# A change to a kernel

A Trainium2 kernel in raw Bass. Each change is traced through the code before it is run; then its result is given, and at the end why.

## The inputs

From the reference program:

~~~python
kernel_name = 'mk_prb_d2_jaxref_r8_c8ced8'
~~~

The reference program's inputs, by name, type and shape:

~~~text
L0_attn_x: float32 [2, 512, 256]
L0_attn_Wq: float32 [256, 128]
L0_attn_Wk: float32 [256, 128]
L0_attn_Wkg1: float32 [256, 16]
L0_attn_Wkg2: float32 [16, 128]
L0_attn_bkg2: float32 [128]
L0_attn_Wv: float32 [256, 256]
L0_attn_Wg: float32 [256, 256]
L0_attn_bg: float32 [256]
L0_attn_Wo: float32 [256, 256]
L0_attn_ln1_w: float32 [256]
L0_attn_ln2_w: float32 [256]
L0_attn_W1: float32 [256, 704]
L0_attn_W3: float32 [256, 704]
L0_attn_W2: float32 [704, 256]
L0_ffn_w_gate_up: float32 [2048, 256]
L0_ffn_w_proj: float32 [256, 1024]
L1_attn_w_qkv: float32 [256, 768]
L1_attn_b_qkv: float32 [768]
L1_attn_w_out: float32 [256, 256]
L1_attn_b_out: float32 [256]
L1_ffn_Wq: float32 [256, 256]
L1_ffn_Wk: float32 [256, 256]
L1_ffn_Wv: float32 [256, 256]
L1_ffn_Wo: float32 [256, 256]
L1_ffn_w_ln1: float32 [256]
L1_ffn_w_ln2: float32 [256]
L1_ffn_Wr: float32 [8, 256]
L1_ffn_Wg: float32 [8, 512, 256]
L1_ffn_Wu: float32 [8, 512, 256]
L1_ffn_Wd: float32 [8, 256, 512]
~~~

## The kernel

This version passes the check below. Parts that the changes do not touch are left out, as marked.

~~~python
import math
import numpy as np
import concourse.bass as bass
from concourse import mybir
from concourse.alu_op_type import AluOpType as ALU
F32 = mybir.dt.float32
F32R = mybir.dt.float32r
BF16 = mybir.dt.bfloat16
I32 = mybir.dt.int32
U32 = mybir.dt.uint32
ACT = mybir.ActivationFunctionType
AX = mybir.AxisListType
P = 128
D = 256
KC = D // P
CH = 512
NC = 2
TPC = CH // P
NT = NC * TPC
H = 16
HD = D // H
KD = 8
FF_STEPS = 8
# ... lines 24 to 28 left out
EPS = 1e-5
EPS_F32 = float(np.finfo(np.float32).eps)
RSQRT_SEED = float(0x5F3759DF)
NEG = -1.0e30
# ... lines 33 to 39 stand in the diff
    out, at = [], 0
    for name, n in SEGMENTS:
# ... lines 42 to 46 left out
JOBS = jobs()
# ... lines 48 to 51 left out
NYS = 4
EARLY = 3
# ... lines 54 to 60 stand in the diff
    def tick(self, key):
        self.n += 1
        known = self.order.setdefault(key, self.n)
        assert known == self.n, (key, known, self.n)
        return self.sem, 1
    def upto(self, key):
        return self.sem, self.order.get(key, 1)
def build(nc, orders, w_pack, t_pack, c_pack, r_pack, e_pack, vec_pack, bias_pack, x_in, out):
    from contextlib import ExitStack
    ctx = ExitStack()
    with ctx:
        tallies = {}
        def tally(name):
            tallies[name] = Tally(ctx.enter_context(nc.semaphore(name)), orders.setdefault(name, {}))
            return tallies[name]
# ... lines 76 to 89 left out
        ident = sb("ident", [P], F32)
        rope = sb("rope", [TPC, 8], F32)
        iota8 = sb("iota8", [8], F32)
        one = sb("one", [2], F32)
        maskf = sb("maskf", [P], F32)
        identb = sb("identb", [P], BF16)
        maskb = sb("maskb", [P], BF16)
        vec = sb("vec", [16], F32)
        bias = sb("bias", [1280], F32)
        X = sb("X", [NT, D], F32)
        rows = sb("rows", [NT, ROW], F32)
        XN = rows[:, :, 0:D]
        xa_at = cursor[0]
        XA = sb("XA", [NT, D], F32)
        xt_at = cursor[0]
        XTh = sb("XTh", [KC, NC * CH], F32R)
        XTl = sb("XTl", [KC, NC * CH], F32R)
        x1_at = cursor[0]
        X1h = sb("X1h", [KC, NC * CH], F32R)
        X1l = sb("X1l", [KC, NC * CH], F32R)
        NSTG = 3
# ... lines 111 to 113 left out
        hm = sb("hm", [3, CH], F32)
# ... lines 115 to 117 left out
        mv = sb("mv", [TPC, 2], F32)
        small = sb("small", [12, 64], F32)
# ... lines 120 to 124 left out
        def plan(items, start):
            o, made = start, {}
            for name, shape, dt in items:
                made[name] = at(name, shape, dt, o)
                o += size(shape, dt)
                assert o <= limit, (name, o, limit)
            return made, o
# ... lines 132 to 135 left out
        m1, _ = plan([("w1h", [2, SWH], F32R), ("w1l", [2, SWH], F32R), ("w3h", [2, SWH], F32R),
                      ("w3l", [2, SWH], F32R)], ffw_at)
        qka_at = o
        m2, o = plan([("QT", [NC * CH], F32), ("KT", [NC * CH], F32), ("AT", [NC * CH], F32)], o)
        m3, _ = plan([("w2h", [6, D], F32R), ("w2l", [6, D], F32R)], qka_at)
# ... lines 141 to 144 left out
        o_w_at = proj_w_at + 15 * 1024
        m4, o = plan(names0 + [("sel", [4, P], F32R), ("selt", [15 * H], F32), ("KGh", [CH], F32R), ("KGl", [CH], F32R),
# ... lines 147 to 154 stand in the diff
        for s in range(2):
            q, o = plan([(f"Qs{s}", [H, CH], BF16), (f"Ks{s}", [H, CH], BF16)], slot_at[s])
            stacks.append((q[f"Qs{s}"], q[f"Ks{s}"]))
        qkv_w, _ = plan([("qkv0h", [2 * 768], F32R), ("qkv0l", [2 * 768], F32R), ("qkv1h", [2 * 768], F32R),
# ... lines 159 to 167 left out
        l1a, _ = plan([("P3", [2, 3, 4, CH], BF16)], o)
        l1c, o2 = plan([("qkt", [3, CH], F32), ("rr", [2, CH], F32), ("rt", [2, 4, 4, 8], F32), ("P3c", [4, CH], BF16)], mlp_at)
        p3x, _ = plan([("P3x", [2, 4, CH], BF16)], xa_at)
        wo_w, _ = plan([("wo0h", [512], F32R), ("wo0l", [512], F32R), ("wo1h", [512], F32R), ("wo1l", [512], F32R),
                        ("wrh", [256], F32R), ("wrl", [256], F32R)], x1_at)
# ... lines 173 to 176 left out
        def flat(t):
            a = t[:]
            return a if len(a.shape) == 2 else a.rearrange("p a b -> p (a b)")
        moe, _ = plan([("wall", [NE * EW], F32)], region + 4608)
        m, _ = plan([("xga", [XGA, ROW], F32)], region + 103424)
# ... lines 182 to 190 left out
        m, _ = plan([("yt", [2, NT, D], F32)], region + 4608)
        moe.update(m)
        m, _ = plan([("ys", [NYS, D], F32)], xa_at)
        moe.update(m)
        m, _ = plan([("A3h", [KC, CH], F32R), ("A3l", [KC, CH], F32R)], region + 4608)
# ... lines 196 to 214 left out
        Wh, Wl = {}, {}
# ... lines 216 to 225 left out
        banks = [ctx.enter_context(nc.psum_tensor(f"bank{i}", [P, CH], F32)) for i in range(8)]
        pieces = nc.dram_tensor("pieces", [4, 4, 3, P, CH], BF16).ap()
        results = nc.dram_tensor("results", [(2 * NT + BLOCKS) * P, D], F32).ap()
        sorted_rows = nc.dram_tensor("sorted_rows", [BLOCKS * P, ROW], F32).ap()
# ... lines 230 to 246 left out
        act_chain = tally("act_chain")
        pool_chain = tally("pool_chain")
# ... lines 249 to 254 stand in the diff
        dproj = tally("projection_taken")
        decay = tally("decay_ready")
# ... lines 257 to 264 stand in the diff
        qs = tally("gla_readout")
        red = tally("gla_reduced")
# ... lines 267 to 294 left out
        setup = tally("constants_cast")
# ... lines 296 to 316 left out
        FF = [s for c in range(NC) for s in steps_of(("ff", c))]
        SWS = [s for c in range(NC) for s in steps_of(("sw", c))]
        LAG = 2
# ... lines 320 to 322 left out
        def tile(u):
            a, c = branch(PN[u // TPC])
# ... lines 325 to 382 stand in the diff
            if later_w is not None:
                for k_ in (2 * (i - later_w), 2 * (i - later_w) + 1):
                    if 0 <= k_ < 6:
                        ORDER.append(("w", ("w1", "w3")[k_ // 3], k_ % 3))
# ... lines 387 to 427 left out
        after = {}
# ... lines 429 to 466 left out
        last = [x for k in sorted(after) if k >= N_HEADS for x in after[k]]
# ... lines 468 to 501 left out
        def stack(sp, n, half, j):
            h0, h1 = 8 * half, 8 * half + 8
            Q, K = stacks[n % 2]
            for dst, blk, (row, part, parts) in ((K, 2, STACK_K[j]), (Q, 0, STACK_Q[2 * j]), (Q, 0, STACK_Q[2 * j + 1])):
                src = pieces[n, blk + half, part:part + parts].rearrange("c (r h) t -> (c r) h t", h=8)
                sp.dma_start(dst[row:row + HD * parts, h0:h1, :], src).then_inc(s_stack[n % 2][half], 16)
        @block.sync
# ... lines 509 to 515 stand in the diff
                o += n
            sp.dma_start(vec[:], vec_pack).then_inc(s_const, 16)
            sp.dma_start(bias[:], bias_pack).then_inc(s_const, 16)
            sp.dma_start(X[:, TPC:NT, :], x_in[1].rearrange("(t p) d -> p t d", p=P)).then_inc(s_x[1], 16)
            def load(j):
                if j >= NSTG:
                    sp.wait_ge(*w_split.upto(j - NSTG))
                _n, _c, m, src = JOBS[j]
                sp.dma_start(stg[:, j % NSTG, 0:m], w_pack[:, src:src + m]).then_inc(s_stg[j % NSTG], 16)
# ... lines 525 to 531 stand in the diff
                sp.dma_start(L0["wf"][:, i % 2, :], t_pack[:, p * CH:(p + 1) * CH]).then_inc(s_wf[i % 2], 16)
            for j in range(n0, LAST_JOB["qkv0"] + 1):
# ... lines 534 to 614 left out
        def _(pe):
# ... lines 616 to 619 left out
            def claim(b, who, key):
                if b in held:
                    pe.wait_ge(*held[b][0].upto(held[b][1]))
                held[b] = (who, key)
            def transposes(b, rows, n=TPC):
                for t in range(n):
                    last = nc.tensor.transpose(banks[b][:, t * P:(t + 1) * P], rows(t), ident[:])
                return last
            def product(outap, terms, start=True, stop=True, **kw):
                n = len(terms)
                for i, (a, b_) in enumerate(terms):
                    last = nc.tensor.matmul(outap, a, b_, start=start and i == 0, stop=stop and i == n - 1, **kw)
                return last
            def feature(b, w, n, col, M, xh, xl, c):
                h_, l_ = wv(Wh[w], n), wv(Wl[w], n)
                cs = slice(c * CH, (c + 1) * CH)
# ... lines 636 to 640 left out
            def token(outap, w, n, col, N, xh, xl, t, **kw):
                h_, l_ = wv(Wh[w], n), wv(Wl[w], n)
                ts = slice(t * P, (t + 1) * P)
                terms = []
                for k in range(KC):
                    terms += [(xh[:, k, ts], h_[:, k, col:col + N]), (xh[:, k, ts], l_[:, k, col:col + N]),
                              (xl[:, k, ts], h_[:, k, col:col + N])]
                return product(outap, terms, **kw)
# ... lines 649 to 707 stand in the diff
                for b, gate, who in ((gb, True, sgr), (ub, False, hmr)):
                    claim(b, who, s)
                    key = ("gate" if gate else "up", s)
                    cs = slice(c * CH, (c + 1) * CH)
                    if kind == "ff":
                        if c == 0:
                            pe.wait_ge(*t_put.upto(m // 2 + (0 if gate else 4)))
                        col = (0 if gate else 1024) + m * P
# ... lines 716 to 719 left out
            def mlp_out(s, yb):
# ... lines 721 to 727 left out
                M = SW[m] if kind == "sw" else P
# ... lines 729 to 747 left out
                    last = nc.tensor.matmul(banks[4][:, t:t + 1], L0["acc"][:, c, t * P:(t + 1) * P], one[:, 0:1],
                                            start=t == 0, stop=True, skip_group_check=True)
# ... lines 750 to 768 left out
                nc.tensor.matmul(banks[d % 2][:], L0["sel"][:, v % 4, :], L0["VT"][:, d // 8 * 2 + v // 4, cs], start=True, stop=True)\
# ... lines 770 to 778 left out
                    last = nc.tensor.matmul(banks[2][32 * j:32 * j + 32, :], L0["selt"][:, o:o + 32], readout(i),
                                            start=g % 2 == 0, stop=g % 2 == 1, skip_group_check=True)
# ... lines 781 to 894 left out
            def block_out(i):
# ... lines 896 to 899 left out
                w0 = place_of[i] + 2 * KC * EI
                product(banks[b][:, 0:D], [(moe["hT"][:, i % 2, m * P:(m + 1) * P], wall[:, bass.ds(w0 + m * D, D)])
                                           for m in range(EI // P)])\
                    .then_inc(*mm.tick(("dn", i)))
# ... lines 904 to 910 stand in the diff
                    if it[1] == 0:
                        pe.wait_ge(*setup.upto("sel"))
# ... lines 913 to 1009 left out
                    nc.tensor.matmul(banks[7][:, 0:NE * NT], ones_m, L1["before"][:], start=False, stop=True,
                                     skip_group_check=True)
# ... lines 1012 to 1025 left out
        def _(act):
            def link(ins):
                ins.then_inc(*act_chain.tick(act_chain.n))
                act.wait_ge(*act_chain.upto(act_chain.n - 1))
            def high(dst, b, key, scale=None, M=P):
                act.wait_ge(*mm.upto(key))
                src = banks[b][0:M, :]
                if scale is None:
                    ins = nc.scalar.copy(dst, src)
                else:
                    ins = nc.scalar.activation(dst, src, ACT.Copy, scale=scale)
                ins.then_inc(*hi.tick(key))
            act.wait_ge(s_const, CONSTS)
            def project(c, j):
                cs = slice(c * CH, (c + 1) * CH)
# ... lines 1041 to 1068 stand in the diff
                act.wait_ge(*mm.upto(("gate", s)))
                if s >= 2:
                    act.wait_ge(*hmr.upto(s - 2))
                nc.scalar.activation(sg[0:M, s % 2, :], banks[gb][0:M, :], ACT.Silu).then_inc(*sgr.tick(s))
            def mlp_high(s):
                (kind, c), m, n = steps[s]
                M = SW[m] if kind == "sw" else P
# ... lines 1076 to 1114 left out
                    act.wait_ge(*mm.upto(("st", g, i_)))
                    nc.scalar.activation(pt[:, g % 4, lo_:lo_ + w], banks[b][:, 0:w], ACT.Exp).then_inc(*ex.tick((g, i_)))
# ... lines 1117 to 1128 stand in the diff
                    act.wait_ge(*dproj.upto(("z", it[1])))
                    link(nc.scalar.activation(hm[:, 1, :], hm[:, 0, :], ACT.Abs))
                    nc.scalar.activation(hm[:, 1, :], hm[:, 1, :], ACT.Exp, scale=-1.0).then_inc(*decay.tick(("e", it[1])))
                elif op == "e1":
                    act.wait_ge(*dproj.upto(("e1", it[1])))
                    nc.scalar.activation(hm[:, 1, :], hm[:, 1, :], ACT.Ln).then_inc(*decay.tick(("ln", it[1])))
                elif op == "sp":
                    c = it[1]
                    act.wait_ge(*dproj.upto(("sp", c)))
                    nc.scalar.activation(L0["AT"][:, c * CH:(c + 1) * CH], hm[:, 1, :], ACT.Exp, scale=-1.0 / 16)\
                        .then_inc(*decay.tick(("a", c)))
                elif op == "silug":
                    _, c, pr = it
                    act.wait_ge(*dproj.upto(("g", c, pr)))
                    v = XA[:, c * TPC + 2 * pr:c * TPC + 2 * pr + 2, :]
# ... lines 1144 to 1151 stand in the diff
                    mlp_high(it[1])
                elif op == "ot":
# ... lines 1154 to 1157 left out
                    nc.scalar.copy(L0["OT"][:, half, :], banks[2][:]).then_inc(*ot_copied.tick((c, half)))
# ... lines 1159 to 1161 left out
                elif op in ("got", "xat"):
                    _, c, k = it
                    high(X1h[:, k, c * CH:(c + 1) * CH], spare(c, k), (op, 0, c, k),
                         scale=None if op == "got" else vec[:, 2 + k:3 + k])
# ... lines 1166 to 1245 left out
        def _(dve):
            def tell(ins):
                ins.then_inc(*dve_chain.tick(dve_chain.n))
            def told():
                dve.wait_ge(*dve_chain.upto(dve_chain.n - 1))
            def link(ins):
                tell(ins)
                told()
            def rsqrt_guess(y_, v, n, tmp):
# ... lines 1255 to 1266 stand in the diff
            def stats(src, c):
                for t in range(TPC):
                    tell(nc.vector.bn_stats(st6[:, t, :], src[:, c * TPC + t, :]))
                told()
# ... lines 1271 to 1282 stand in the diff
                for v, dst, r in (rows if layer == 1 else rows[::-1]):
                    for t in range(TPC):
                        g = c * TPC + t
                        ins = nc.vector.tensor_scalar(dst[:, g, :], X[:, g, :], mv[:, t, 0:1], r[:, t:t + 1], ALU.subtract, ALU.mult)
                        if t < TPC - 1:
                            tell(ins)
                    ins.then_inc(*xn_ready.tick((layer, c, v)))
                for v in ("xt", "x1"):
                    dve.wait_ge(*xn_ready.upto((layer, c, v)))
            def low(dst, b, hi_t, key, scale=None):
                dve.wait_ge(*hi.upto(key))
                if scale is None:
                    ins = nc.vector.tensor_tensor(dst, banks[b][:], hi_t.bitcast(F32), ALU.subtract)
                else:
                    ins = nc.vector.scalar_tensor_tensor(dst, banks[b][:], scale, hi_t.bitcast(F32), ALU.mult, ALU.subtract)
                ins.then_inc(*lo.tick(key))
# ... lines 1299 to 1344 stand in the diff
                    if p < 8:
                        dst, n = L0["wgu"][:, :, 2 * p * P:(2 * p + 2) * P], 2 * P
# ... lines 1347 to 1353 stand in the diff
                M = SW[m] if kind == "sw" else P
                dve.wait_ge(*mm.upto(("up", s)))
# ... lines 1356 to 1368 left out
                nc.vector.tensor_scalar(v, banks[4][:, 0:TPC], 1.0 / 1024, EPS_F32, ALU.mult, ALU.add).then_inc(*dproj.tick(("ss", c)))
# ... lines 1370 to 1381 left out
                nc.vector.tensor_tensor(banks[i % 2][:], L0["KT"][:, c * CH:(c + 1) * CH], banks[i % 2][:], ALU.mult)\
# ... lines 1383 to 1573 left out
                nc.vector.tensor_tensor(before, upto_, both, ALU.subtract).then_inc(*mixed.tick("before"))
# ... lines 1575 to 1593 left out
                    tell(nc.vector.tensor_reduce(L1["slot"][:, j, :], L1["place"][:, j].rearrange("p e t -> p t e"), AX.X, ALU.add))
                told()
                nc.vector.tensor_copy(L1["slot_i"][:], L1["slot"][:]).then_inc(*placed.tick("rank"))
            def place_owners():
# ... lines 1598 to 1617 left out
                nc.vector.tensor_copy(small[:, 9, 0:1], w_rows[:, 0:1]).then_inc(*placed.tick("owner"))
            for it in ORDER:
# ... lines 1620 to 1643 stand in the diff
                    nc.vector.tensor_scalar(hm[:, 1, :], hm[:, 1, :], 1.0, None, ALU.add).then_inc(*dproj.tick(("e1", it[1])))
                elif op == "sp":
                    dve.wait_ge(*dproj.upto(("neg", it[1])))
                    dve.wait_ge(*decay.upto(("ln", it[1])))
                    nc.vector.tensor_tensor(hm[:, 1, :], hm[:, 1, :], hm[:, 2, :], ALU.add).then_inc(*dproj.tick(("sp", it[1])))
                elif op == "scan":
# ... lines 1650 to 1656 stand in the diff
                elif op == "ss":
                    ff_out(it[1])
# ... lines 1659 to 1664 left out
                elif op in ("got", "xat"):
                    _, c, k = it
                    cs = slice(c * CH, (c + 1) * CH)
                    low(X1l[:, k, cs], spare(c, k), X1h[:, k, cs], (op, 0, c, k),
                        scale=None if op == "got" else vec[:, 2 + k:3 + k])
# ... lines 1670 to 1774 left out
        def _(pool):
            def split_job(j):
# ... lines 1777 to 1779 left out
                src = stg[:, j % NSTG, 0:m]
                nc.gpsimd.tensor_scalar(h_, src, 1.0, 0.0, ALU.mult, ALU.add).then_inc(*pool_chain.tick(pool_chain.n))
                pool.wait_ge(*pool_chain.upto(pool_chain.n - 1))
                nc.gpsimd.tensor_tensor(l_, src, h_.bitcast(F32), ALU.subtract).then_inc(*w_split.tick(j))
            def seg(name):
# ... lines 1785 to 1792 stand in the diff
                if kind == "sw":
                    pool.wait_ge(*ahr.upto(s))
                    nc.gpsimd.tensor_tensor(al[0:M, s % 3, :], hm[0:M, s % 3, :], ah[0:M, s % 3, :].bitcast(F32),
                                            ALU.subtract).then_inc(*alr.tick(s))
                else:
                    pool.wait_ge(*sqr.upto(s))
                    if m == 0:
                        ins = nc.gpsimd.tensor_scalar(L0["acc"][:, c, :], L0["sq"][:, 0, :], 1.0, 0.0, ALU.mult, ALU.add)
                    else:
                        pool.wait_ge(*accr.upto(s - 1))
                        ins = nc.gpsimd.tensor_tensor(L0["acc"][:, c, :], L0["acc"][:, c, :], L0["sq"][:, 0, :], ALU.add)
# ... lines 1804 to 1811 left out
                nc.gpsimd.tensor_tensor(readout(i), L0["QT"][:, c * CH:(c + 1) * CH], L0["S"][:, i % 2, :],
                                        ALU.mult).then_inc(*qs.tick(i))
            def rotate(u):
# ... lines 1815 to 1818 left out
                for dst, src, w in ((rt[:, 0], qv[:, :, 0:4], wide(0, 4)), (rt[:, 1, :, 0:2], qv[:, :, 2:4], wide(4, 2)),
                                    (rt[:, 1, :, 2:4], qv[:, :, 0:2], wide(6, 2))):
                    nc.gpsimd.tensor_tensor(dst, src, w, ALU.mult).then_inc(*pool_chain.tick(pool_chain.n))
                pool.wait_ge(*pool_chain.upto(pool_chain.n - 1))
                nc.gpsimd.tensor_tensor(qv[:, :, 0:4], rt[:, 0], rt[:, 1], ALU.add).then_inc(*rotated.tick(("qkt", u)))
                pool.wait_ge(*rotated.upto(("qkt", u)))
# ... lines 1825 to 1831 stand in the diff
                elif op == "w":
                    if it[1] == "w2":
                        pool.wait_ge(*red.upto(N_GLA // 4 - 1))
                    elif it[1] in ("w1", "w3"):
                        pool.wait_ge(*y.upto(FF[-1]))
                    elif it[1] in ("wo0", "wo1", "wr"):
                        pool.wait_ge(*mm.upto(("v", N_TILES // 2 - 1)))
                    else:
                        pool.wait_ge(*mm.upto(("st", 3 * H - 1, 2)))
# ... lines 1841 to 1902 left out
def pack_inputs(inp):
    f = {k: np.asarray(v) for k, v in inp.items()}
    def rows(w, n=None):
        K, N = w.shape
# ... lines 1907 to 1930 left out
    pr = f["L0_ffn_w_proj"].reshape(2, P, 2, 4, P).transpose(4, 0, 2, 3, 1).reshape(P, -1)
    t_pack = np.concatenate([gu, pr], 1)
    vec = np.zeros((P, 16), np.float32)
# ... lines 1934 to 1941 left out
def constants(ln2):
    ident = np.eye(P, dtype=np.float32)
    r = np.arange(P)
    sel = (r[:, None, None] % 64 == (np.arange(4)[None, :, None] * H + (r // KD)[None, None, :])).astype(np.float32)
    selt = np.zeros((P, 15 * H), np.float32)
    selt[r, 7 * H + r // KD] = 1
    pos = (np.arange(TPC)[None, :] * P + r[:, None]).astype(np.float32)
    inv = (1.0 / np.float32(10000.0) ** (np.arange(0, 4, 2, dtype=np.float32) / 4)).astype(np.float32)
    ang = (pos[:, :, None] * inv).astype(np.float32)
    co, si = np.cos(ang), np.sin(ang)
    rope = np.concatenate([co, co, -si, si], 2).astype(np.float32)
# ... lines 1953 to 1959 stand in the diff
             "blocks": np.broadcast_to(np.arange(BLOCKS), (P, BLOCKS)), "ln2": np.broadcast_to(ln2, (P, D))}
    r_pack = np.concatenate([route[n] for n, _ in ROUTE], 1).astype(np.float32)
    return c_pack, r_pack
def kernel(**inputs):
    import concourse.bacc as _bacc
    from concourse.bass_utils import run_bass_kernel_spmd as _run
    w_pack, t_pack, e_pack, vec, bias = pack_inputs(inputs)
# ... lines 1967 to 1982 left out
~~~

## The check

Each version is built for the chip and then run in the instruction-level simulator with its race detector on. The run must end, and the outputs must be finite and agree with the reference within bounds. A version can fail by a data race, a semaphore race, a deadlock, NaN or inf, wrong values, a read of memory that it has not written, or a refusal by the build. The simulator fills memory that was never written with NaN and refuses most reads of bytes that still belong to an earlier tile.

## Change 1, to the kernel above

~~~diff
--- before.py
+++ after.py
@@ -33,7 +33,7 @@
 STACK_Q = [(0, 0, 1), (16, 0, 1), (32, 0, 1), (48, 1, 1), (64, 1, 1), (80, 2, 1)]
 STACK_K = [(0, 0, 3), (48, 0, 2), (80, 0, 1)]
 STG = 512
-SEGMENTS = [("kg1", 2 * P), ("q", 2 * P), ("k", 2 * P), ("v", 2 * D), ("g", 2 * D), ("kg2", P), ("o", 2 * D),
+SEGMENTS = [("kg1", 2 * P), ("q", 2 * P), ("k", 2 * P), ("kg2", P), ("v", 2 * D), ("g", 2 * D), ("o", 2 * D),
             ("w1", 2 * SWH), ("w3", 2 * SWH), ("w2", 6 * D), ("qkv1", 2 * 768), ("qkv0", 2 * 768),
             ("wo1", 2 * D), ("wr", 2 * P), ("wo0", 2 * D)]
 def jobs():
@@ -54,7 +54,7 @@
 XGA = 11
 XG_PARTS = [(0, NC * CH // P), (NC * CH // P, NC * CH // P + XGA), (NC * CH // P + XGA, BLOCKS)]
 ROUTE = [("tri", P), ("ones", P), ("carry", NE * NT), ("blocks", BLOCKS), ("ln2", D)]
-CONST = [("ident", P), ("sel", 4 * P), ("selt", 15 * H), ("rope", TPC * 8), ("iota", 8), ("one", 2), ("mask", P), ("grp", 3 * P)]
+CONST = [("ident", P), ("sel", 4 * P), ("selt", 15 * H), ("rope", TPC * 8), ("iota", 8), ("one", 2), ("mask", P), ("grp", 2 * P)]
 class Tally:
     def __init__(self, sem, order):
         self.sem, self.order, self.n = sem, order, 0
@@ -147,8 +147,8 @@
                       ("sq", [1, CH], F32), ("acc", [2, CH], F32)], o)
         m5, o1 = plan([("OT", [2, CH], F32), ("otok", [TPC, D], F32), ("cen", [TPC, D], F32)], proj_w_at)
         assert o1 <= o_w_at
-        m6, o2 = plan([("wf", [2, CH], F32), ("ab", [2, CH], BF16), ("sgn", [2, CH], BF16), ("scl", [2, CH], BF16),
-                       ("tern", [2, CH], BF16), ("over", [2, CH], BF16), ("grp", [3, P], BF16)], o)
+        m6, o2 = plan([("wf", [2, CH], F32), ("ab", [4, CH], BF16), ("sgn", [4, CH], BF16), ("scl", [2, CH], BF16),
+                       ("tern", [2, CH], BF16), ("over", [2, CH], BF16), ("grp", [2, P], BF16)], o)
         L0 = {**r0, **m0, **m1, **m2, **m3, **m4, **m5, **m6}
         slot_at = [region + 50176, region]
         stacks = []
@@ -249,6 +249,8 @@
         mm = tally("products_done")
         w_split = tally("weights_split")
         xn_ready = tally("normed_ready")
+        factors = tally("norm_factors")
+        xn_pool = tally("normed_by_gpsimd")
         hi = tally("high_parts")
         lo = tally("low_parts")
         proj = tally("projection_copied")
@@ -257,8 +259,8 @@
         sgl = tally("silu_g_ready")
         t_abs = tally("ternary_abs")
         t_scl = tally("ternary_scale")
-        t_sgn = tally("ternary_signs_kept")
-        t_over = tally("ternary_excess")
+        t_sgn = tally("ternary_digits")
+        t_over = tally("ternary_difference")
         t_put = tally("ternary_stored")
         ug = tally("gla_update")
         sc = tally("gla_state")
@@ -325,58 +327,64 @@
             return a, c, c * TPC + u % TPC
         PIECES = [0, 4, 8, 10, 1, 5, 2, 6, 9, 11, 3, 7]
         N_GLA = NC * H
-        V_BANK, G_BANK = 4, 6
-        def x_bank(v, k):
-            return k if v == "xt" else (2, 4)[k]
+        def x_bank(c, v, k):
+            if c == 0:
+                return (2 if v == "x1" else 6) + k
+            return 4 + k if v == "x1" else 3
+        def p_bank(c, j):
+            return ((0, 1, 2, 4, 5, 6, 7, 3), (4, 5, 5, 4, 5, 4, 5, 4))[c][j]
         VALUE = [0, 2, 4, 6, 1, 3, 5, 7]
         def readout(i):
             return L0["QS"][:, i % 8, :] if i % 8 < 2 else QSX[:, i % 8 - 2, :]
-        ff_slot = {2 + int(1.5 * s): s for s in FF}
+        ff_slot = {6 + int(1.5 * s): s for s in FF}
         later = {10: [("ot", 0, 0)], 18: [("ot", 0, 1)], 34: [("ot", 1, 1)]}
         GN = [("otok", 0, 0), ("otok", 0, 1), ("gn", 0, 0), ("gn", 0, 1), ("gn", 0, 2), ("got", 0, 0), ("got", 0, 1),
               ("wo", 0, 0), ("wo", 0, 1), ("rms", 0, 0), ("xat", 0, 0), ("xat", 0, 1)]
         for x, at_ in zip(GN, [19, 20, 21, 24, 24, 25, 26, 27, 28, 30, 32, 33]):
             later.setdefault(at_, []).append(x)
         later.setdefault(26, []).append(("ot", 1, 0))
-        def stages(slot, *which):
-            return [("tern", PIECES[slot], w) for w in which] if slot < len(PIECES) else []
+        def tern(slot, stage):
+            return [("tern", PIECES[slot], stage)] if 0 <= slot < len(PIECES) else []
         def begin(slot):
-            return [("ternA", PIECES[slot])] if slot < len(PIECES) else []
-        T_AHEAD = 3
+            return [("ternA", PIECES[slot])] if 0 <= slot < len(PIECES) else []
+        AHEAD = 0
         pj = lambda c, *js: [("proj", c, j) for j in js]
-        ORDER = [("norm", 0, 0), ("norm", 0, 1), ("tr", 0), ("norm", 1, 0), ("norm", 1, 1), ("cast",)] + pj(0, 0, 1, 2, 3, 4, 5, 6, 7)
-        ORDER += [("tr", 1)] + begin(0) + [("z", 0)] + pj(1, 0) + stages(0, 0) + pj(1, 1, 2) + [("e1", 0)] + stages(0, 1) + begin(1)
-        ORDER += pj(1, 3) + stages(0, 2) + pj(1, 4) + stages(0, 3) + [("sp", 0)] + stages(1, 0) + pj(1, 5) + begin(2) + stages(1, 1)
-        ORDER += pj(1, 6) + stages(1, 2) + pj(1, 7) + [("z", 1)] + stages(1, 3) + stages(2, 0) + [("e1", 1)] + stages(2, 1, 2, 3)
-        later[0] = [("sp", 1)]
+        low_at = lambda c, *js: [("low", c, j) for j in js]
+        tr = lambda c, v, *ks: [("tr", c, v, k) for k in ks]
+        ORDER = [("norm", 0, 0), ("norm", 0, 1)] + tr(0, "x1", 0, 1) + [("norm", 1, "stat")] + pj(0, 0) + [("cast",)] + pj(0, 1, 2, 7)
+        ORDER += [("z", 0), ("norm", 1, "guess")] + pj(0, 3) + [("e1", 0), ("norm", 1, "newton")] + low_at(0, 3) + pj(0, 4)
+        ORDER += [("sp", 0)] + low_at(0, 4) + [("norm", 1, 1)] + pj(0, 5, 6) + begin(0)
+        second = {0: tr(1, "x1", 0, 1) + low_at(0, 5), 1: pj(1, 0, 1) + low_at(0, 6), 2: pj(1, 7) + [("z", 1)] + pj(1, 2),
+                  3: pj(1, 3) + [("e1", 1)] + tr(0, "xt", 0), 4: low_at(1, 3) + [("sp", 1)] + pj(1, 4) + tr(0, "xt", 1),
+                  5: low_at(1, 4) + pj(1, 5, 6) + low_at(1, 5, 6), 15: tr(1, "xt", 0), 16: tr(1, "xt", 1)}
         for c in range(NC):
             for pr in range(2):
-                later[2 + 2 * c + pr] = [("silug", c, pr)]
+                later.setdefault(6 + 2 * c + pr, []).append(("silug", c, pr))
         last_in = later_w = None
         for i in range(N_GLA + 4):
-            p = i + T_AHEAD
-            ORDER += begin(p) + stages(p, 0)
+            p = i + AHEAD
+            ORDER += tern(p - 2, 2)
             for op, stage in (("rep", 0), ("upd", 1)):
                 if 0 <= i - stage < N_GLA:
                     ORDER.append((op, i - stage))
-            ORDER += stages(p, 1)
+            ORDER += tern(p - 1, 1)
             for op, stage in (("scan", 1), ("read", 2)):
                 if 0 <= i - stage < N_GLA:
                     ORDER.append((op, i - stage))
-            ORDER += stages(p, 2)
             if last_in is not None:
                 ORDER.append(("hm", last_in))
                 last_in = None
+            ORDER += second.get(i, [])
             if 0 <= i - 3 < N_GLA and (i - 3) % 4 == 3:
                 ORDER.append(("red", (i - 3) // 4))
-            ORDER += stages(p, 3)
             if i in ff_slot:
                 last_in = ff_slot[i]
                 ORDER.append(("in", last_in))
-                if last_in >= LAG:
-                    ORDER.append(("out", last_in - LAG))
-                    if (last_in - LAG) % FF_STEPS == FF_STEPS - 1:
-                        ORDER.append(("ss", (last_in - LAG) // FF_STEPS))
+            ORDER += tern(p, 0) + begin(p + 1)
+            if i in ff_slot and last_in >= LAG:
+                ORDER.append(("out", last_in - LAG))
+                if (last_in - LAG) % FF_STEPS == FF_STEPS - 1:
+                    ORDER.append(("ss", (last_in - LAG) // FF_STEPS))
             if i - 1 in ff_slot and ff_slot[i - 1] == FF[-1]:
                 ORDER += [("out", s) for s in FF[-LAG:]] + [("ss", NC - 1)]
                 later_w = i + 1
@@ -509,7 +517,7 @@
         def _(sp):
             sp.dma_start(X[:, 0:TPC, :], x_in[0].rearrange("(t p) d -> p t d", p=P)).then_inc(s_x[0], 16)
             o = 0
-            for (name, n), t in zip(CONST, (ident, L0["wf"], L0["selt"], rope, iota8, one, maskf, L0["acc"])):
+            for (name, n), t in zip(CONST, (ident, L0["acc"], L0["selt"], rope, iota8, one, maskf, L0["sq"])):
                 src = c_pack[:, o:o + n]
                 dst = flat(t)[:, 0:n]
                 sp.dma_start(dst, src).then_inc(s_const, 16)
@@ -525,7 +533,6 @@
             n0 = LAST_JOB["o"] + 1
             for j in range(n0):
                 load(j)
-            sp.wait_ge(*setup.upto("sel"))
             for i, p in enumerate(PIECES):
                 if i >= 2:
                     sp.wait_ge(*t_abs.upto((PIECES[i - 2], 1)))
@@ -649,59 +656,53 @@
             def wait_w(name):
                 pe.wait_ge(*w_split.upto(LAST_JOB[name]))
             pe.wait_ge(s_const, CONSTS)
-            def rows_to_features(c):
-                for v, src in (("x1", XA), ("xt", XN)):
-                    pe.wait_ge(*xn_ready.upto((0, c, v)))
-                    for k in range(KC):
-                        b = x_bank(v, k)
-                        key = (v, 0, c, k)
-                        claim(b, lo, key)
-                        transposes(b, lambda t: src[:, c * TPC + t, k * P:(k + 1) * P]).then_inc(*mm.tick(key))
+            def rows_to_features(c, v, k):
+                src = XA if v == "x1" else XN
+                pe.wait_ge(*(xn_pool if c else xn_ready).upto((0, c, v)))
+                b, key = x_bank(c, v, k), (v, 0, c, k)
+                claim(b, lo, key)
+                transposes(b, lambda t: src[:, c * TPC + t, k * P:(k + 1) * P]).then_inc(*mm.tick(key))
             def project(c, j):
                 if j == 0:
                     for k in range(KC):
                         pe.wait_ge(*lo.upto(("x1", 0, c, k)))
+                b = p_bank(c, j)
                 if j < 5:
-                    b, w, n, col, who, key = [(0, "kg1", P, 0, lo, ("kg", 0, c)), (1, "q", P, 0, proj, ("q", c)),
-                                              (2, "k", P, 0, dproj, ("k", c)), (V_BANK, "v", D, 0, lo, ("v", 0, c, 0, 1)),
-                                              (V_BANK + 1, "v", D, P, lo, ("v", 0, c, 1, 1))][j]
+                    w, n, col, who, key = [("kg1", P, 0, lo, ("kg", 0, c)), ("q", P, 0, proj, ("q", c)), ("k", P, 0, dproj, ("k", c)),
+                                           ("v", D, 0, lo, ("v", 0, c, 0, 1)), ("v", D, P, lo, ("v", 0, c, 1, 1))][j]
                     wait_w(w)
                     claim(b, who, key)
                     feature(b, w, n, col, P, X1h, X1l, c).then_inc(*mm.tick(key[0:4]))
                 elif j < 7:
                     pr = j - 5
                     wait_w("g")
-                    claim(G_BANK + pr, dproj, ("g", c, pr))
+                    claim(b, dproj, ("g", c, pr))
                     for i in range(2):
-                        last = token(banks[G_BANK + pr][:, i * D:(i + 1) * D], "g", D, 0, D, X1h, X1l, c * TPC + 2 * pr + i)
+                        last = token(banks[b][:, i * D:(i + 1) * D], "g", D, 0, D, X1h, X1l, c * TPC + 2 * pr + i)
                     last.then_inc(*mm.tick(("g", c, pr)))
                 else:
                     wait_w("kg2")
                     pe.wait_ge(*lo.upto(("kg", 0, c)))
-                    claim(0, dproj, ("z", c))
-                    product(banks[0][:], [(Wh["kg2"][:], L0["KGh"][:]), (Wh["kg2"][:], L0["KGl"][:]),
+                    claim(b, dproj, ("z", c))
+                    product(banks[b][:], [(Wh["kg2"][:], L0["KGh"][:]), (Wh["kg2"][:], L0["KGl"][:]),
                                           (Wl["kg2"][:], L0["KGh"][:])]).then_inc(*mm.tick(("z", c)))
             def ternary(p, stage):
-                i = PIECES.index(p) % 2
-                ab, scl, over = L0["ab"][:, i, :], L0["scl"][:, i, :], L0["over"][:, i, :]
-                same_group, minus_half, minus = (L0["grp"][:, j, :] for j in range(3))
-                kw = dict(skip_group_check=True)
+                i = PIECES.index(p)
+                ab, scl, over = L0["ab"][:, i % 4, :], L0["scl"][:, i % 2, :], L0["over"][:, i % 2, :]
+                same_group, minus_half = L0["grp"][:, 0, :], L0["grp"][:, 1, :]
+                claim(3, (t_scl, t_sgn, t_put)[stage], p)
                 if stage == 0:
                     pe.wait_ge(*t_abs.upto((p, 0)))
                     pe.wait_ge(*setup.upto("grp"))
-                    claim(3, t_put, p)
-                    last = nc.tensor.matmul(banks[3][:], same_group, ab, start=True, stop=True, **kw)
+                    last = nc.tensor.matmul(banks[3][:], same_group, ab, start=True, stop=True)
                 elif stage == 1:
                     pe.wait_ge(*t_scl.upto(p))
-                    nc.tensor.matmul(banks[3][:], identb[:], ab, start=True, stop=False, **kw)
-                    last = nc.tensor.matmul(banks[3][:], minus_half, scl, start=False, stop=True, **kw)
-                elif stage == 2:
-                    pe.wait_ge(*t_sgn.upto(p))
-                    last = nc.tensor.matmul(banks[3][:], minus_half, scl, start=False, stop=True, **kw)
+                    nc.tensor.matmul(banks[3][:], identb[:], ab, start=True, stop=False)
+                    last = nc.tensor.matmul(banks[3][:], minus_half, scl, start=False, stop=True)
                 else:
                     pe.wait_ge(*t_over.upto(p))
-                    nc.tensor.matmul(banks[3][:], identb[:], ab, start=True, stop=False, **kw)
-                    last = nc.tensor.matmul(banks[3][:], minus, over, start=False, stop=True, **kw)
+                    nc.tensor.matmul(banks[3][:], identb[:], ab, start=True, stop=False)
+                    last = nc.tensor.matmul(banks[3][:], identb[:], over, start=False, stop=True)
                 last.then_inc(*mm.tick(("tern", p, stage)))
             def mlp_in(s, gb, ub):
                 (kind, c), m, n = steps[s]
@@ -904,7 +905,7 @@
             for it in ORDER:
                 op = it[0]
                 if op == "tr":
-                    rows_to_features(it[1])
+                    rows_to_features(*it[1:])
                 elif op == "proj":
                     project(it[1], it[2])
                 elif op == "rep":
@@ -1041,28 +1042,26 @@
                 if j == 0:
                     if c == 1:
                         act.wait_ge(*mm.upto(("z", 0)))
-                    high(L0["KGh"][:], 0, ("kg", 0, c))
+                    high(L0["KGh"][:], p_bank(c, 0), ("kg", 0, c))
                 elif j == 1:
                     act.wait_ge(*mm.upto(("q", c)))
-                    nc.scalar.copy(L0["QT"][:, cs], banks[1][:]).then_inc(*proj.tick(("q", c)))
+                    nc.scalar.copy(L0["QT"][:, cs], banks[p_bank(c, 1)][:]).then_inc(*proj.tick(("q", c)))
                 elif j in (3, 4):
                     value_high(c, j - 3)
             def value_high(c, h2):
                 cs = slice(c * CH, (c + 1) * CH)
                 act.wait_ge(*mm.upto(("v", 0, c, h2)))
                 for s in range(2):
-                    nc.scalar.copy(L0["VT"][0:64, 2 * h2 + s, cs], banks[V_BANK + h2][64 * s:64 * s + 64, :])\
+                    nc.scalar.copy(L0["VT"][0:64, 2 * h2 + s, cs], banks[p_bank(c, 3 + h2)][64 * s:64 * s + 64, :])\
                         .then_inc(*hi.tick(("v", 0, c, h2, s)))
             def absolute(p):
                 i = PIECES.index(p)
                 act.wait_ge(s_wf[i % 2], 16 * (i // 2 + 1))
-                if i >= 2:
-                    act.wait_ge(*t_put.upto(PIECES[i - 2]))
-                nc.scalar.activation(L0["ab"][:, i % 2, :], L0["wf"][:, i % 2, :], ACT.Abs).then_inc(*t_abs.tick((p, 0)))
-                nc.scalar.activation(L0["sgn"][:, i % 2, :], L0["wf"][:, i % 2, :], ACT.Sign).then_inc(*t_abs.tick((p, 1)))
-            def excess(p):
-                act.wait_ge(*mm.upto(("tern", p, 2)))
-                nc.scalar.copy(L0["over"][:, PIECES.index(p) % 2, :], banks[3][:]).then_inc(*t_over.tick(p))
+                if i >= 4:
+                    act.wait_ge(*mm.upto(("tern", PIECES[i - 4], 2)))
+                    act.wait_ge(*t_sgn.upto(PIECES[i - 4]))
+                nc.scalar.activation(L0["ab"][:, i % 4, :], L0["wf"][:, i % 2, :], ACT.Abs).then_inc(*t_abs.tick((p, 0)))
+                nc.scalar.activation(L0["sgn"][:, i % 4, :], L0["wf"][:, i % 2, :], ACT.Sign).then_inc(*t_abs.tick((p, 1)))
             def mlp_gate(s, gb):
                 (kind, c), m, n = steps[s]
                 M = SW[m] if kind == "sw" else P
@@ -1117,12 +1116,12 @@
             for it in ORDER:
                 op = it[0]
                 if op == "tr":
-                    c = it[1]
+                    _, c, v, k = it
                     cs = slice(c * CH, (c + 1) * CH)
-                    for k in range(KC):
-                        high(X1h[:, k, cs], x_bank("x1", k), ("x1", 0, c, k), scale=vec[:, k:k + 1])
-                    for k in range(KC):
-                        high(XTh[:, k, cs], x_bank("xt", k), ("xt", 0, c, k))
+                    if v == "x1":
+                        high(X1h[:, k, cs], x_bank(c, v, k), ("x1", 0, c, k), scale=vec[:, k:k + 1])
+                    else:
+                        high(XTh[:, k, cs], x_bank(c, v, k), ("xt", 0, c, k))
                 elif op == "proj":
                     project(it[1], it[2])
                 elif op == "z":
@@ -1144,8 +1143,6 @@
                     nc.scalar.activation(v, v, ACT.Silu).then_inc(*sgl.tick((c, pr)))
                 elif op == "ternA":
                     absolute(it[1])
-                elif op == "tern" and it[2] == 2:
-                    excess(it[1])
                 elif op == "in":
                     mlp_gate(it[1], mlp_banks(it[1])[0])
                 elif op == "hm":
@@ -1255,12 +1252,13 @@
                 t_ = small[:, tmp, 0:n]
                 link(nc.vector.tensor_single_scalar(t_.bitcast(I32), v.bitcast(I32), 1, ALU.logical_shift_right))
                 link(nc.vector.tensor_scalar(y_.bitcast(I32), t_.bitcast(I32), -1.0, RSQRT_SEED, ALU.mult, ALU.add))
-            def newton(y_, v, n, tmp, times):
+            def newton(y_, v, n, tmp, times, told_by=None):
                 t_ = small[:, tmp, 0:n]
-                for _ in range(times):
+                for i in range(times):
                     link(nc.vector.scalar_tensor_tensor(t_, y_, -0.5, v, ALU.mult, ALU.mult))
                     link(nc.vector.tensor_tensor(t_, t_, y_, ALU.mult))
-                    link(nc.vector.scalar_tensor_tensor(y_, t_, 1.5, y_, ALU.add, ALU.mult))
+                    last = told_by if told_by and i == times - 1 else link
+                    last(nc.vector.scalar_tensor_tensor(y_, t_, 1.5, y_, ALU.add, ALU.mult))
             def rsqrt(y_, v, n, tmp):
                 rsqrt_guess(y_, v, n, tmp)
                 newton(y_, v, n, tmp, 3)
@@ -1271,12 +1269,20 @@
                 for t in range(TPC):
                     tell(nc.vector.bn_aggr(mv[:, t, :], st6[:, t, :]))
                 told()
-            def norm_stats(layer, c):
-                stats(X, c)
+            def norm_stats(layer, c, part=None):
+                if part in (None, "stat"):
+                    stats(X, c)
                 v, r = small[:, 0, 0:2 * TPC], small[:, 1, 0:2 * TPC]
-                tell(nc.vector.tensor_scalar(v[:, 0:TPC], mv[:, :, 1], EPS, None, ALU.add))
-                link(nc.vector.tensor_scalar(v[:, TPC:2 * TPC], mv[:, :, 1], 1.0 + EPS, EPS * EPS, ALU.mult, ALU.add))
-                rsqrt(r, v, 2 * TPC, 4)
+                if part in (None, "guess"):
+                    tell(nc.vector.tensor_scalar(v[:, 0:TPC], mv[:, :, 1], EPS, None, ALU.add))
+                    link(nc.vector.tensor_scalar(v[:, TPC:2 * TPC], mv[:, :, 1], 1.0 + EPS, EPS * EPS, ALU.mult, ALU.add))
+                    rsqrt_guess(r, v, 2 * TPC, 4)
+                    newton(r, v, 2 * TPC, 4, 1)
+                if part is None:
+                    newton(r, v, 2 * TPC, 4, 2)
+                elif part == "newton":
+                    newton(r, v, 2 * TPC, 4, 2, lambda ins: ins.then_inc(*factors.tick(c)))
+                    dve.wait_ge(*factors.upto(c))
             def norm_rows(layer, c):
                 r1, r2 = small[:, 1, 0:TPC], small[:, 1, TPC:2 * TPC]
                 rows = [("xt", XN, r1), ("x1", XA, r2)]
@@ -1299,46 +1305,49 @@
             def project(c, j):
                 cs = slice(c * CH, (c + 1) * CH)
                 if j == 0:
-                    low(L0["KGl"][:], 0, L0["KGh"][:], ("kg", 0, c))
+                    low(L0["KGl"][:], p_bank(c, 0), L0["KGh"][:], ("kg", 0, c))
                 elif j == 2:
                     dve.wait_ge(*mm.upto(("k", c)))
-                    nc.vector.tensor_scalar(L0["KT"][:, cs], banks[2][:], HD ** -0.5, None, ALU.mult).then_inc(*dproj.tick(("k", c)))
+                    nc.vector.tensor_scalar(L0["KT"][:, cs], banks[p_bank(c, 2)][:], HD ** -0.5, None, ALU.mult).then_inc(*dproj.tick(("k", c)))
                 elif j in (3, 4):
                     value_low(c, j - 3)
                 elif j in (5, 6):
                     gate_rows(c, j - 5)
-                elif j == 7:
+                else:
                     decay_rows(c)
             def value_low(c, h2):
                 cs = slice(c * CH, (c + 1) * CH)
                 for s in range(2):
                     dve.wait_ge(*hi.upto(("v", 0, c, h2, s)))
-                    nc.vector.tensor_tensor(L0["VT"][64:128, 2 * h2 + s, cs], banks[V_BANK + h2][64 * s:64 * s + 64, :],
+                    nc.vector.tensor_tensor(L0["VT"][64:128, 2 * h2 + s, cs], banks[p_bank(c, 3 + h2)][64 * s:64 * s + 64, :],
                                             L0["VT"][0:64, 2 * h2 + s, cs].bitcast(F32), ALU.subtract)\
                         .then_inc(*lo.tick(("v", 0, c, h2, s)))
             def gate_rows(c, pr):
                 dve.wait_ge(*mm.upto(("g", c, pr)))
                 t0 = c * TPC + 2 * pr
-                nc.vector.tensor_tensor(XA[:, t0:t0 + 2, :], banks[G_BANK + pr][:].rearrange("p (t d) -> p t d", t=2),
+                nc.vector.tensor_tensor(XA[:, t0:t0 + 2, :], banks[p_bank(c, 5 + pr)][:].rearrange("p (t d) -> p t d", t=2),
                                         bias[:, 0:D].unsqueeze(1).broadcast_to([P, 2, D]), ALU.add)\
                     .then_inc(*dproj.tick(("g", c, pr)))
             def decay_rows(c):
                 dve.wait_ge(*mm.upto(("z", c)))
                 if c == 1:
                     dve.wait_ge(*decay.upto(("a", 0)))
-                nc.vector.tensor_scalar(hm[:, 0, :], banks[0][:], vec[:, 8:9], None, ALU.add).then_inc(*dproj.tick(("z", c)))
+                nc.vector.tensor_scalar(hm[:, 0, :], banks[p_bank(c, 7)][:], vec[:, 8:9], None, ALU.add).then_inc(*dproj.tick(("z", c)))
                 dve.wait_ge(*dproj.upto(("z", c)))
                 nc.vector.tensor_scalar(hm[:, 2, :], hm[:, 0, :], -1.0, 0.0, ALU.mult, ALU.max)\
                     .then_inc(*dproj.tick(("neg", c)))
             def ternary(p, stage):
                 i = PIECES.index(p)
-                scl, tern = L0["scl"][:, i % 2, :], L0["tern"][:, i % 2, :]
+                scl, digit = L0["scl"][:, i % 2, :], L0["tern"][:, i % 2, :]
                 dve.wait_ge(*mm.upto(("tern", p, stage)))
                 if stage == 0:
+                    if i >= 2:
+                        dve.wait_ge(*t_over.upto(PIECES[i - 2]))
+                        dve.wait_ge(*mm.upto(("tern", PIECES[i - 2], 1)))
                     nc.vector.tensor_scalar(scl, banks[3][:], 1.0 / 64, 1e-8, ALU.mult, ALU.max).then_inc(*t_scl.tick(p))
                 elif stage == 1:
                     dve.wait_ge(*t_abs.upto((p, 1)))
-                    nc.vector.scalar_tensor_tensor(tern, banks[3][:], 0.0, L0["sgn"][:, i % 2, :], ALU.is_gt, ALU.mult)\
+                    nc.vector.scalar_tensor_tensor(digit, banks[3][:], 0.0, L0["sgn"][:, i % 4, :], ALU.is_gt, ALU.mult)\
                         .then_inc(*t_sgn.tick(p))
                 else:
                     dve.wait_ge(*t_sgn.upto(p))
@@ -1347,7 +1356,7 @@
                     else:
                         rt, q4 = (p - 8) // 2, (p - 8) % 2 * 4
                         dst, n = L0["wpr"][:, q4:q4 + 4, rt * P:(rt + 1) * P], P
-                    nc.vector.tensor_tensor(dst, banks[3][:].rearrange("p (k n) -> p k n", n=n), tern.rearrange("p (k n) -> p k n", n=n),
+                    nc.vector.tensor_tensor(dst, banks[3][:].rearrange("p (k n) -> p k n", n=n), digit.rearrange("p (k n) -> p k n", n=n),
                                             ALU.mult).then_inc(*t_put.tick(p))
             def mlp(s, ub):
                 (kind, c), m, n = steps[s]
@@ -1620,24 +1629,27 @@
                 op = it[0]
                 if op == "norm":
                     _, c, stage = it
-                    if stage == 0:
+                    if stage in (0, "stat"):
                         dve.wait_ge(s_x[c], 16)
-                    (norm_stats if stage == 0 else norm_rows)(0, c)
+                    if stage == 1 and c == 0:
+                        norm_rows(0, c)
+                    elif stage != 1:
+                        norm_stats(0, c, stage or None)
                 elif op == "cast":
                     nc.vector.tensor_copy(identb[:], ident[:]).then_inc(*setup.tick("identb"))
                     nc.vector.tensor_copy(maskb[:], maskf[:]).then_inc(*setup.tick("maskb"))
-                    nc.vector.tensor_copy(flat(L0["grp"]), flat(L0["acc"])[:, 0:3 * P]).then_inc(*setup.tick("grp"))
-                    nc.vector.tensor_copy(flat(L0["sel"]), flat(L0["wf"])[:, 0:4 * P]).then_inc(*setup.tick("sel"))
+                    nc.vector.tensor_copy(flat(L0["grp"]), flat(L0["sq"])[:, 0:2 * P]).then_inc(*setup.tick("grp"))
+                    nc.vector.tensor_copy(flat(L0["sel"]), flat(L0["acc"])[:, 0:4 * P]).then_inc(*setup.tick("sel"))
                 elif op == "tr":
-                    c = it[1]
+                    _, c, v, k = it
                     cs = slice(c * CH, (c + 1) * CH)
-                    if c == 0:
+                    if (c, v, k) == (0, "x1", 0):
                         dve.wait_ge(s_const, CONSTS)
-                    for k in range(KC):
-                        low(X1l[:, k, cs], x_bank("x1", k), X1h[:, k, cs], ("x1", 0, c, k), scale=vec[:, k:k + 1])
-                    for k in range(KC):
-                        low(XTl[:, k, cs], x_bank("xt", k), XTh[:, k, cs], ("xt", 0, c, k))
-                elif op == "proj":
+                    if v == "x1":
+                        low(X1l[:, k, cs], x_bank(c, v, k), X1h[:, k, cs], ("x1", 0, c, k), scale=vec[:, k:k + 1])
+                    else:
+                        low(XTl[:, k, cs], x_bank(c, v, k), XTh[:, k, cs], ("xt", 0, c, k))
+                elif op == "proj" and it[2] in (0, 2, 7) or op == "low":
                     project(it[1], it[2])
                 elif op == "e1":
                     dve.wait_ge(*decay.upto(("e", it[1])))
@@ -1650,7 +1662,7 @@
                     gla_scan(it[1])
                 elif op == "upd":
                     gla_update(it[1])
-                elif op == "tern" and it[2] != 2:
+                elif op == "tern":
                     ternary(it[1], it[2])
                 elif op == "hm":
                     mlp(it[1], mlp_banks(it[1])[1])
@@ -1785,8 +1797,23 @@
                 for j in range(len(JOBS)):
                     if JOBS[j][0] == name:
                         split_job(j)
-            for n in ("kg1", "q", "k", "v", "g", "kg2", "o"):
+            for n in ("kg1", "q", "k", "kg2", "v", "g", "o"):
                 seg(n)
+            def norm_rows(c):
+                r1, r2 = small[:, 1, 0:TPC], small[:, 1, TPC:2 * TPC]
+                pool.wait_ge(*factors.upto(c))
+                for v, dst, r in (("x1", XA, r2), ("xt", XN, r1)):
+                    for t in range(TPC):
+                        g = c * TPC + t
+                        ins = nc.gpsimd.tensor_scalar(dst[:, g, :], X[:, g, :], mv[:, t, 0:1], r[:, t:t + 1], ALU.subtract, ALU.mult)
+                    ins.then_inc(*xn_pool.tick((0, c, v)))
+            def difference(p):
+                i = PIECES.index(p)
+                pool.wait_ge(*t_scl.upto(p))
+                if i >= 2:
+                    pool.wait_ge(*mm.upto(("tern", PIECES[i - 2], 2)))
+                nc.gpsimd.tensor_tensor(L0["over"][:, i % 2, :], L0["scl"][:, i % 2, :], L0["ab"][:, i % 4, :], ALU.subtract)\
+                    .then_inc(*t_over.tick(p))
             def mlp(s):
                 (kind, c), m, n = steps[s]
                 M = SW[m] if kind == "sw" else P
@@ -1825,7 +1852,11 @@
             qkv_jobs = [j for j in range(len(JOBS)) if JOBS[j][0] in ("qkv0", "qkv1")]
             for it in ORDER:
                 op = it[0]
-                if op == "read":
+                if op == "norm" and it[1:] == (1, 1):
+                    norm_rows(1)
+                elif op == "tern" and it[2] == 1:
+                    difference(it[1])
+                elif op == "read":
                     read_out(it[1])
                 elif op == "hm":
                     mlp(it[1])
@@ -1953,7 +1984,7 @@
     iota = np.broadcast_to(np.arange(8, dtype=np.float32), (P, 8))
     parts = {"ident": ident, "sel": sel.reshape(P, -1), "selt": selt, "rope": rope.reshape(P, -1), "iota": iota,
              "one": np.ones((P, 2), np.float32), "mask": np.where(r[None, :] > r[:, None], NEG, 0.0),
-             "grp": np.concatenate([r[:, None] // 64 == r[None, :] // 64, -0.5 * ident, -ident], 1)}
+             "grp": np.concatenate([r[:, None] // 64 == r[None, :] // 64, -0.5 * ident], 1)}
     c_pack = np.concatenate([parts[n] for n, _ in CONST], 1).astype(np.float32)
     route = {"tri": r[:, None] < r[None, :], "ones": np.ones((P, P)),
              "carry": np.broadcast_to(np.arange(NE * NT) % NT > 0, (P, NE * NT)),
~~~

### Trace

1. Hunks in order.
- `SEGMENTS`: kg2 moves before v and g.
- `CONST`: grp shrinks to 2*P.
- m6: `ab` and `sgn` go from 2 to 4 slots, `grp` from 3 to 2.
- `factors` and `xn_pool` are new tallies; `t_over` changes meaning.
- `x_bank(c,v,k)` and `p_bank(c,j)` replace fixed banks. `ff_slot` starts at 6. ORDER is rewritten, with split tr, delayed `low` and `second`.
- SP: sel is staged in `acc`, grp in `sq`; the wait on setup "sel" goes.
- PE: transposes per (c,v,k), and a claim of bank 3 at each ternary stage.
- ACT: `excess` is removed, `absolute` uses i%4.
- DVE: norm is split into stat, guess and newton; ternary has three stages.
- Pool: gains `norm_rows(1)` and `difference`.
- Constants: `-ident` is dropped.

2. Weight order. Pool splits `("kg1","q","k","kg2","v","g","o")`, which matches SEGMENTS, so `w_split.tick(j)` counts j+1 in job order. "o" is still the last of the seven, so `n0` is unchanged in meaning. The packing of `w_pack` is left out.

3. Constant staging. sel needs 512 columns and `acc` holds 1024. grp needs 256 and `sq` holds 512. The zip order matches CONST. Is the removed SP wait still needed? It protected sel inside `wf`. The cast now reads `flat(L0["acc"])[:, 0:4 * P]`, so wf loads meet no constant. Could a later writer of `acc` or `sq` overtake the cast? Those writers follow the first MLP products (slot 6). PE waits `setup.upto("sel")` at the first rep, in slot 0, so they come after the cast. DVE waits CONSTS at tr(0,x1,0), before the cast. Closed.

4. Space. `ab` and `sgn` each grow by 2048 bytes and grp shrinks by 256, so m6 grows by 3840. `plan` asserts against `limit`, but the start of m6 cannot be formed from the printed lines.

5. Split norm of c=1. "stat" rewrites `mv` after `norm_rows(0,0)`, which ends by waiting `xn_ready` for both outputs. "guess" makes v and one Newton step, "newton" makes two more, three in total as before. The last step increments `factors` to 1 and Pool waits `factors.upto(1)` = 1. X of c=1 was awaited by DVE through `s_x[1]` before stat, so Pool inherits that order. Pool reads fp32 SBUF with `[P,1]` scalars and touches no PSUM. Four tensor_scalars share one increment, on the last. The Trainium skill says each Q7 core starts N+1 when it finishes its share of N, and an instruction completes only when all cores are done. The last completion therefore covers the earlier three. No Pool instruction reads another's output here.

6. Can DVE overwrite `mv` or `small` row 1 before Pool has read them? The next printed users are ss (after out 7, slot 19) and gn (slot 21). DVE does low(xt,1) at slots 15 and 16, which wait `hi`, which waits `mm`, which waits `xn_pool.upto((0,1,"xt"))`. Both Pool outputs precede them. Closed by the `xn_pool` wait in `rows_to_features`.

7. Banks, prelude. x1 c=0 takes 2 and 3. Projections c=0 take j0→0, j1→1, j2→2, j7→3, j3→4, j4→5, j5→6, j6→7. Bank 2 waits lo(x1,k0), bank 3 waits lo(x1,k1), by claim. On z: DVE `proj(0,7)` gives hm, ACT z gives "e", DVE e1, ACT ln, DVE sp, ACT a. In each queue e1 comes before sp, and low(0,3) waits only on `hi` from ACT's proj(0,3), which ACT issues before e1. No cycle.

8. Banks, slots 0 to 5.
- Slot 0: tr(1,x1) to 4 and 5, claiming lo of v(0), made by low(0,3) and low(0,4) in the prelude.
- Slot 1: kg to 4, q to 5.
- Slot 2: z to 4 after lo(kg); k to 5 after proj(q).
- Slot 3: v half 0 to 4 after dproj(z,1); tr(0,xt,0) to 6 after g(0,0), made in slot 0.
- Slot 4: low(1,3), v half 1 to 5 after dproj(k,1), tr(0,xt,1) to 7 after g(0,1), made in slot 1.
- Slot 5: low(1,4), then g to 4 and 5 after both lows.

GLA replication uses banks 0 and 1 and readout uses bank 2, so c=1 avoids them. Every consumer is earlier in DVE or ACT order than the claim that needs it.

9. Is any c=1 projection too late? The ot positions (10, 18, 26, 34) put chunk 1 of the GLA from i=16, and its inputs end in slot 5. XA chunk 0 is overwritten by gate_rows only after `mm` g, behind the x1 transposes in PE order; chunk 1 likewise. XN survives to slots 4 and 16. XT of c=0 is ready by slot 4 against step 0 at slot 6; XT of c=1 by slot 16 against step 8 at slot 18. silug c=1 is at 8 and 9, after slot 5.

10. Ternary bank 3. In slot p PE does stage 2 of p-2, stage 1 of p-1, stage 0 of p. The claims are t_scl(p-1), t_put(p-2), t_sgn(p-1). At p=5: t_scl(4) came in slot 4, t_put(3) and t_sgn(4) come earlier in slot 5 on DVE. At p=0 the holder is dproj(z,0). The last stage 2 is in slot 13, and tr(1,xt) takes bank 3 in 15 and 16, the second behind lo of the first.

11. Ternary buffers.
- `ab[i%4]`: ACT waits `mm` (tern, i-4, 2); PE waited t_over(i-4) there, so Pool's read is done too.
- `sgn[i%4]`: `t_sgn.upto(PIECES[i - 4])`.
- `scl[i%2]`: DVE waits t_over(i-2) and `mm` stage 1 of i-2.
- `over[i%2]`: Pool waits `mm` stage 2 of i-2.
- Digit slot: stage 1 of i follows PE's claim on t_put(i-1), which covers i-2.
- `wf`: SP still waits t_abs(i-2, 1), after both ACT reads.

Pool's t_scl wait implies PE read `ab`, hence ACT wrote it.

12. Values. Before, over was bf16(ab - scl) and the result ab - over. Now over is bf16(scl - ab) and the result ab + over: the same magnitude and rounding. Each group opens with start=True.

13. Ternary deadlines. Stage 2 of index i falls in slot i+2. Gate step 0 (slot 6) needs pieces 0 and 4, slots 2 and 3. Step 2 (slot 9) needs 1 and 5, slots 6 and 7. Step 4 (slot 12) needs 2 and 6, slots 8 and 9. Step 6 (slot 15) needs 3 and 7, slots 12 and 13. Projection pieces 8 and 10 land in slots 4 and 5, before out(0) at slot 9; 9 and 11 in slots 10 and 11. No wait points forward.

14. hm reuse. ACT's sp(1) reads hm in slot 4. DVE's first MLP is in slot 7, where its own `mm` "up" wait is printed. Gate lines come after sp on ACT, but DVE's wait on sgr is left out.

15. Weighing. Unseen: the space total, unprinted users of the renamed bank helpers, and any leftover wait on `xn_ready` for (0,1). Every printed wait has an earlier producer and every reused slot a covering wait. The riskiest new access is Pool's read of `mv` and `small` row 1, closed by `xn_pool` through `mm`, `hi` and `lo` before the next statistics. A pass is forecast.

Verdict before the run: it passes the check (chance of passing: 75 in 100).

### Result

The version passed the check.

## Why change 1 passed

A near version deadlocked:

~~~text
DeadlockException: Deadlock detected!
simulate(): machine quiescent with 15 timeline(s) still parked — deadlock:
  Core 0: DVE waits for ACT, ACT waits for PE, PE waits for DVE.
  Core 0: DVE is stuck at I-7795 (TensorScalarPtr, kernel.py:1302): high_parts (Sem151) is 7 and must be >= 8. ACT I-5942 (Activation, kernel.py:1036) would add 1, but ACT is stuck at it; 38 more ins
~~~

From that version to this one:

~~~diff
--- before.py
+++ after.py
@@ -251,4 +251,5 @@
         xn_ready = tally("normed_ready")
         factors = tally("norm_factors")
+        xn_pool = tally("normed_by_gpsimd")
         hi = tally("high_parts")
         lo = tally("low_parts")
@@ -658,5 +659,5 @@
             def rows_to_features(c, v, k):
                 src = XA if v == "x1" else XN
-                pe.wait_ge(*xn_ready.upto((0, c, v)))
+                pe.wait_ge(*(xn_pool if c else xn_ready).upto((0, c, v)))
                 b, key = x_bank(c, v, k), (v, 0, c, k)
                 claim(b, lo, key)
@@ -1806,5 +1807,5 @@
                         g = c * TPC + t
                         ins = nc.gpsimd.tensor_scalar(dst[:, g, :], X[:, g, :], mv[:, t, 0:1], r[:, t:t + 1], ALU.subtract, ALU.mult)
-                    ins.then_inc(*xn_ready.tick((0, c, v)))
+                    ins.then_inc(*xn_pool.tick((0, c, v)))
             def difference(p):
                 i = PIECES.index(p)
~~~

The easiest break is the handover of chunk 1's normalised rows from DVE to Pool. A `Tally` keeps one running count per semaphore, and `upto(key)` returns the position at which `tick` recorded the key. That position follows the order in which the engine bodies are built, DVE before Pool, and is sure to be the position at run time when one engine does all the ticking.

The near version let Pool tick `xn_ready`. DVE had ticked it for chunk 0 and, through the shared `norm_rows(layer, c)`, ticks it again for layer 1. Pool's keys therefore come after layer 1's: likely 7 and 8, after 2 for chunk 0 and 4 for layer 1. PE's wait for `(0, 1, "x1")` needs layer 1 increments that DVE reaches only later.

The message fits. `high_parts` at 7 is two x1 copies, one kg and four v parts. The eighth is chunk 1's first x1 copy, which ACT cannot make without PE, and PE waits for DVE. The message does not print PE's semaphore.

Here `xn_pool` is ticked by Pool alone, so its values are 1 and 2. The wait `(xn_pool if c else xn_ready)` selects it, and both come from Pool after `factors` reaches 1. The rule comes from the code of `Tally`.

The trace in hindsight. The forecast was right. Steps 5 and 6 carried it: Pool starts after `factors.upto(1)`, and PE's `xn_pool` wait stands before the transposes and before `mv` and `small` are reused. The trace never asked why Pool needs a tally of its own, which is the risk that the near version met. Step 4 left the space total open; the pass shows that it fits. Step 14's left-out sgr wait, the unseen helpers of step 15 and the packing of `w_pack` in step 2 rested on left-out lines; the pass settles them for the simulator, not for a chip.

To carry over. When work moves to another engine in code whose wait values are numbered by build order, check that each counter is still ticked by one engine only, and that each awaited position is reached before the waiter's own dependents.
